# A change to a kernel

A Trainium2 kernel in raw Bass. Each change is traced through the code before it is run; then its result is given, and at the end why.

## The inputs

The reference program's inputs, by name, type and shape:

~~~text
L0_attn_x: float32 [8, 512, 128]
L0_attn_alpha: float32 []
L0_attn_Wq: float32 [128, 128]
L0_attn_bq: float32 [128]
L0_attn_Wk: float32 [128, 128]
L0_attn_bk: float32 [128]
L0_attn_Wv: float32 [128, 128]
L0_attn_bv: float32 [128]
L0_attn_W_o: float32 [16, 8, 8]
L0_attn_Wfc: float32 [128, 128]
L0_attn_bfc: float32 [128]
L0_ffn_router_w: float32 [8, 128]
L0_ffn_expert_bias: float32 [8]
L0_ffn_w1: float32 [8, 256, 128]
L0_ffn_w3: float32 [8, 256, 128]
L0_ffn_w2: float32 [8, 128, 256]
L0_ffn_sw1: float32 [2, 256, 128]
L0_ffn_sw3: float32 [2, 256, 128]
L0_ffn_sw2: float32 [2, 128, 256]
L1_attn_Wq: float32 [128, 128]
L1_attn_Wk: float32 [128, 128]
L1_attn_Wv: float32 [128, 128]
L1_attn_Wo: float32 [128, 128]
L1_ffn_w_g: float32 [8, 128]
L1_ffn_c_fc: float32 [8, 128, 512]
L1_ffn_c_proj: float32 [8, 512, 128]
~~~

## The kernel

This version passes the check below. Parts that the changes do not touch are left out, as marked.

~~~python
from contextlib import ExitStack
import concourse.bass as bass
from concourse import mybir
ALU = mybir.AluOpType
ACT = mybir.ActivationFunctionType
AX = mybir.AxisListType
F32 = mybir.dt.float32
F32R = mybir.dt.float32r
BF16 = mybir.dt.bfloat16
I32 = mybir.dt.int32
P = 128
B, S, D = 8, 512, 128
TOK = B * S
TPC = S // P
TILES = TOK // P
H, HD = 16, 8
E = 8
NSH = 2
HID0, HID1 = 256, 512
HB0, HB1 = HID0 // P, HID1 // P
U0, U1 = NSH + E, E
CAP = int(1.25 * TOK * 2 / E)
EPS = 1e-5
NEG = -1e30
WIN = 2 * P
HALO = 64
INV_SQRT = 1.0 / float(HD) ** 0.5
CLAMP = 2e6
FAR = float(2 ** 21)
def macaron(nc, x, alpha, w_qkv0, bias_rows0, wo0, wo0_t, wfc0, router0, expert_bias, up0, down0,
            w_qkv1, wo1, router1, up1, down1, out, stop_after=99):
    ctx = ExitStack()
    with ctx:
        def sb(name, shape, dt=F32, stack=ctx):
            return stack.enter_context(nc.sbuf_tensor(name, shape, dt))
        def sem(name):
            return ctx.enter_context(nc.semaphore(name))
        ps = ctx.enter_context(nc.psum_tensor("ps", [P, 8, 512], F32))
        X = sb("X", [P, TILES, D])
        XT = sb("XT", [P, TOK])
        up1_hi = sb("up1_hi", [P, U1, HID1], F32R)
        up1_lo = sb("up1_lo", [P, U1, HID1], F32R)
        dn1 = sb("dn1", [P, U1, HB1, D])
        ident = sb("ident", [P, P])
        ident_b = sb("ident_b", [P, P], BF16)
        before = sb("before", [P, P], BF16)
        ones_b = sb("ones_b", [P, P], BF16)
        ones_f = sb("ones_f", [P, P])
        half_neg = sb("half_neg", [P, TPC])
        rw = [sb("rw0", [P, E]), sb("rw1", [P, E])]
        ebias = sb("ebias", [P, 2, E])
# ... lines 52 to 84 left out
        ENGINES = 4
        def barrier(eng, k):
            eng.drain().then_inc(bar, 1)
            eng.wait_ge(bar, ENGINES * (k + 1))
        def tiles_of(c):
            return X[:, bass.ds(TPC * c, TPC), :]
        def norm_stats_vector(eng, s, i, c):
            eng.drain()
            for t in range(TPC):
                eng.bn_stats(bn[:, t, :], X[:, bass.ds(TPC * c + t, 1), :].rearrange("p a d -> p (a d)"))
            eng.drain()
            for t in range(TPC):
                eng.bn_aggr(mv[:, t, :], bn[:, t, :])
            eng.drain()
            eng.tensor_scalar(var_eps[:, :], mv[:, :, 1], EPS, None, ALU.add).then_inc(s["var_ready"], 1)
        def norm_apply_vector(eng, s, i, c):
            eng.wait_ge(s["rstd_ready"], i + 1)
            eng.wait_ge(s["tr_done"], i + 1)
            for t in range(TPC):
                last = eng.tensor_scalar(xn[:, t, :], X[:, bass.ds(TPC * c + t, 1), :].rearrange("p a d -> p (a d)"),
                                         mv[:, t, 0:1], rstd[:, t:t + 1], ALU.subtract, ALU.mult)
            last.then_inc(s["xn_ready"], 1)
        def norm_logits_vector(eng, s, i, c, lay):
            eng.wait_ge(s["lg_done"], i + 1)
            lg = ps[:, 7, 0:TPC * E].rearrange("p (t e) -> p t e", e=E)
            dst = logits[:, bass.ds(TPC * c, TPC), :]
            eng.tensor_tensor(dst, lg, ebias[:, lay, :].unsqueeze(1).to_broadcast([P, TPC, E]),
                              ALU.add).then_inc(s["lg_copied"], 1)
        def norm_gpsimd(eng, s, i):
            eng.wait_ge(s["var_ready"], i + 1)
            eng.tensor_tensor(rstd[:, :], var_eps[:, :], half_neg[:, :], ALU.pow).then_inc(s["rstd_ready"], 1)
        def norm_turn_tensor(eng, s, i, bank=6):
            eng.wait_ge(s["xn_ready"], i + 1)
            eng.wait_ge(s["xt_copied"], 2 * i + 2)
            for t in range(TPC):
                last = eng.transpose(ps[:, bank, t * P:(t + 1) * P], xn[:, t, :], ident[:, :])
            last.then_inc(s["tr_done"], 1)
        def norm_logits_tensor(eng, s, i, lay):
            eng.wait_ge(s["xt_copied"], 2 * i + 4)
            eng.wait_ge(s["lg_copied"], i + 1)
            for t in range(TPC):
                last = eng.matmul(ps[:, 7, t * E:(t + 1) * E], xT_c[:, t * P:(t + 1) * P], rw[lay][:, :],
                                  start=True, stop=True)
            last.then_inc(s["lg_done"], 1)
        def norm_scalar(eng, s, i, c, lay, bank=6):
            eng.wait_ge(s["tr_done"], i + 2)
            if lay is not None:
                eng.wait_ge(s["lg_copied"], i + 1)
            eng.activation(xT_c[:, :], ps[:, bank, :], ACT.Copy).then_inc(s["xt_copied"], 1)
            eng.activation(XT[:, bass.ds(c * S, S)], ps[:, bank, :], ACT.Copy).then_inc(s["xt_copied"], 1)
        def norm_credits_tensor(eng, s):
            eng.sem_inc(s["tr_done"], 1)
        def norm_credits_scalar(eng, s):
            eng.sem_inc(s["xt_copied"], 2)
        def norm_credits_vector(eng, s, lay):
            if lay is not None:
                eng.sem_inc(s["lg_copied"], 1)
        def norm_vector(eng, s, i, c, lay):
            norm_stats_vector(eng, s, i, c)
            norm_apply_vector(eng, s, i, c)
            if lay is not None:
                norm_logits_vector(eng, s, i, c, lay)
        def norm_tensor(eng, s, i, lay):
            norm_turn_tensor(eng, s, i)
            if lay is not None:
                norm_logits_tensor(eng, s, i, lay)
        def last_chunk(c):
            return (c + (B - 1)) % B
        def ffn_shape(lay):
            return (U0, HB0, 2, 2) if lay == 0 else (U1, HB1, 1, 4)
        def split_gpsimd(eng, s, XS, i, c):
            eng.wait_ge(s["xs_free"], i + 1)
            hi = XS[:, bass.ds((i % 2) * 2 * S, S)]
            lo = XS[:, bass.ds((i % 2) * 2 * S + S, S)]
            xt = XT[:, bass.ds(c * S, S)]
            eng.tensor_copy(hi, xt)
            eng.drain()
            eng.tensor_tensor(lo, xt, hi.bitcast(F32), ALU.subtract).then_inc(s["split_done"], 1)
        def ffn_tensor(eng, s, lay, XS, hT, w_hi, w_lo, dn, nxt):
            U, HB, G, RING = ffn_shape(lay)
# ... lines 165 to 203 left out
        def ffn_scalar(eng, s, lay, act_out, nxt):
            U, HB, G, RING = ffn_shape(lay)
# ... lines 206 to 220 left out
        def ffn_vector(eng, s, lay, act_out, hT, acc, nxt):
            U, HB, G, RING = ffn_shape(lay)
# ... lines 223 to 261 left out
        def ffn_gpsimd(eng, s, XS, nxt):
            split_gpsimd(eng, s, XS, 0, 0)
            with eng.Fori(0, B) as c:
                if nxt != "end":
                    norm_gpsimd(eng, s, c)
                split_gpsimd(eng, s, XS, c + 1, (c + 1) % B)
            if nxt != "end":
                norm_gpsimd(eng, s, B)
        def route_vector(eng, buf, n, lay):
            work, oh, oh_b, m, ex, pr, rank, tot, cum, incr = buf
            def be(a):
                return a.unsqueeze(2).to_broadcast([P, TILES, E])
# ... lines 274 to 332 left out
        def route_scalar(eng, buf, n):
            ex = buf[4]
            eng.wait_ge(step, n + 2)
            eng.activation(ex[:, 1, :], ex[:, 0, :], ACT.Exp).then_inc(step, 1)
        def route_tensor(eng, buf, n, lay):
            oh_b = buf[2]
            if lay == 1:
                eng.wait_ge(step, n + 3)
                rhs = oh_b[:, :, :, :].rearrange("p k e t -> p (k e t)")
                eng.matmul(ps[:, 0, :], before[:, :], rhs, start=True, stop=True)
                eng.matmul(ps[:, 1, :], ones_b[:, :], rhs, start=True, stop=True).then_inc(step, 1)
        ROUTE_STEPS = [3, 4]
        def route_buffers(stack, phase):
            def b(name, shape, dt=F32):
                return sb(f"{phase}_{name}", shape, dt, stack)
            return [b("r_work", [P, 3, TILES, E]), b("r_oh", [P, 2, TILES, E]), b("r_ohb", [P, 2, E, TILES], BF16),
                    b("r_m", [P, 3, TILES]), b("r_ex", [P, 3, TILES]), b("r_pr", [P, 2, TILES]),
                    b("r_rank", [P, 2, TILES, E]), b("r_tot", [P, E, 2, TILES]), b("r_cum", [P, E, 2 * TILES]), incr]
# ... lines 351 to 353 left out
        def run(name, body):
            with nc.Block() as block:
                body(block)
        OUT = 7
        def project_tensor(eng, s, c, lay, xa):
            eng.wait_ge(s["xs_ready"], c + 1)
            for t in range(TPC):
                last = eng.matmul(ps[:, t, 0:3 * D], xa[:, t * P:(t + 1) * P], qkv_w[lay][:, :],
                                  start=True, stop=True)
            last.then_inc(s["pj_done"], 1)
        def tail_steps(s, lay, rows_of, on, oT, rden):
            def turn_out_tensor(eng, n, t):
                eng.wait_ge(s["ot_copied"], TPC * n)
                eng.wait_ge(s["on_ready"], TPC * n + t)
                for g in range(4):
                    last = eng.transpose(ps[:, OUT, g * P:(g + 1) * P], rows_of(t, g), ident[:, :])
                last.then_inc(s["on_tr"], 1)
            def divide_vector(eng, n, t):
                eng.wait_ge(s["on_tr"], TPC * n + t + 1)
                v = ps[:, OUT, :].rearrange("p (h r) -> p h r", r=32)
                eng.reciprocal(rden, v[:, :, HD])
                eng.drain()
                eng.tensor_tensor(on[:, t, :].rearrange("p (h d) -> p h d", d=HD), v[:, :, 0:HD],
                                  rden.unsqueeze(2).to_broadcast([P, H, HD]), ALU.mult).then_inc(s["on_ready"], 1)
            def turn_back_tensor(eng, n):
                eng.wait_ge(s["on_ready"], TPC * (n + 1))
                for t in range(TPC):
                    last = eng.transpose(ps[:, OUT, t * P:(t + 1) * P], on[:, t, :], ident[:, :])
                last.then_inc(s["oT_tr"], 1)
            def copy_back_scalar(eng, n):
                eng.wait_ge(s["oT_tr"], n)
                eng.activation(oT[:, :], ps[:, OUT, :], ACT.Copy).then_inc(s["oT_ready"], 1)
            def project_out_tensor(eng, n):
                eng.wait_ge(s["oT_ready"], n)
                for t in range(TPC):
                    last = eng.matmul(ps[:, OUT, t * P:(t + 1) * P], oT[:, t * P:(t + 1) * P], out_w[lay][:, :],
                                      start=True, stop=True)
                last.then_inc(s["o_done"], 1)
            def residual_vector(eng, n, chunk):
                eng.wait_ge(s["o_done"], n)
                x_c = tiles_of(chunk)
                eng.tensor_tensor(x_c, x_c, ps[:, OUT, :].rearrange("p (t d) -> p t d", d=D),
                                  ALU.add).then_inc(s["x_added"], 1)
            return (turn_out_tensor, divide_vector, turn_back_tensor, copy_back_scalar, project_out_tensor,
                    residual_vector)
        r0 = ExitStack()
        bq_s, bk, bv, bfc = (sb(n, [P, D], F32, r0) for n in ("bq_s", "bk", "bv", "bfc"))
# ... lines 401 to 405 left out
        with ExitStack() as st:
# ... lines 407 to 415 left out
            def body(block):
                s = sems["P"]
                @block.sync
                def _(eng):
# ... lines 420 to 423 left out
                    eng.dma_start(ebias[:, 0, :], expert_bias.to_broadcast([P, E])).then_inc(load["small"], 16)
                    eng.dma_start(alpha_s[:, :], alpha.to_broadcast([P, 1])).then_inc(load["small"], 16)
                    for n, dst in enumerate((bq_s, bk, bv, bfc)):
                        eng.dma_start(dst[:, :], bias_rows0[n:n + 1, :].to_broadcast([P, D])).then_inc(load["small"], 16)
                    eng.wait_ge(consts_ready, 1)
                    for h in range(H):
                        eng.dma_start(wo_t[h * HD:(h + 1) * HD, h * HD:(h + 1) * HD], wo0_t[h]).then_inc(load["small"], 16)
                    eng.dma_start(stage[:, :], up0).then_inc(load["up0"], 16)
                    eng.dma_start(dn0[:, :, :, :], down0).then_inc(load["rest"], 16)
# ... lines 433 to 479 left out
                def _(eng):
                    for c in range(B):
                        eng.wait_ge(s["tr_done"], c + 1)
                        eng.activation(XT[:, c * S:(c + 1) * S], ps[:, c % 6, :], ACT.Copy).then_inc(s["xt_copied"], 1)
                    eng.wait_ge(load["up0"], 16)
                    eng.activation(up0_hi[:, :, :].rearrange("p u n -> p (u n)"), stage[:, :],
                                   ACT.Copy).then_inc(s["split_done"], 1)
                    eng.wait_ge(step, 1)
                    eng.activation(out_w[0][:, :], ps[:, 6, 0:D], ACT.Copy)
                    barrier(eng, 0)
                @block.vector
                def _(eng):
                    eng.wait_ge(load["x"], 16)
                    for c in range(B):
# ... lines 494 to 500 left out
                        eng.tensor_scalar(var_0[:, tiles[0]:tiles[0] + TPC], mv_0[:, tiles[0]:tiles[0] + TPC, 1], EPS,
                                          None, ALU.add).then_inc(s["var_ready"], 1)
                    for c in range(B):
                        eng.wait_ge(s["rstd_ready"], c + 1)
# ... lines 505 to 520 left out
        def ffn_phase(name, lay, nxt):
# ... lines 522 to 525 left out
            U, HB, G, RING = ffn_shape(lay)
            load_number = 2 if name == "F1b" else 1
            w_hi, w_lo, dn = (up0_hi, up0_lo, dn0) if lay == 0 else (up1_hi, up1_lo, dn1)
            with ExitStack() as st:
                XS = sb(f"{name}_xs", [P, 2 * 2 * S], F32R, st)
# ... lines 531 to 533 left out
                with ExitStack() as st2:
                    buf = route_buffers(st2, name)
                    route_done = sem(f"{name}_route_done")
                    def body_r(block):
# ... lines 538 to 541 left out
                            def _(eng):
                                eng.wait_ge(bar, ENGINES * b0)
                                eng.dma_start(w_raw[:, :], up1).then_inc(load["up1"], 16)
                                eng.dma_start(dn1[:, :, :, :], down1).then_inc(load["dn1"], 16)
                            @block.gpsimd
                            def _(eng):
                                eng.wait_ge(up1_top, load_number)
                                eng.tensor_tensor(w_rest, w_raw[:, :], w_top.bitcast(F32),
                                                  ALU.subtract).then_inc(up1_split, 1)
                        @block.vector
                        def _(eng):
                            route_vector(eng, buf, n0, lay)
                            eng.drain().then_inc(route_done, 1)
                            eng.wait_ge(route_done, 3)
                        @block.scalar
                        def _(eng):
                            route_scalar(eng, buf, n0)
                            if lay == 1:
                                eng.wait_ge(load["up1"], 16 * load_number)
                                eng.activation(w_top, w_raw[:, :], ACT.Copy).then_inc(up1_top, 1)
                            eng.drain().then_inc(route_done, 1)
                            eng.wait_ge(route_done, 3)
                        @block.tensor
                        def _(eng):
                            route_tensor(eng, buf, n0, lay)
                            if lay == 1:
                                eng.wait_ge(load["dn1"], 16 * load_number)
                                eng.wait_ge(up1_split, load_number)
                            eng.drain().then_inc(route_done, 1)
                            eng.wait_ge(route_done, 3)
# ... lines 572 to 574 left out
                    def _(eng):
                        ffn_tensor(eng, s, lay, XS, hT, w_hi, w_lo, dn, nxt)
                        barrier(eng, b0)
                    @block.scalar
                    def _(eng):
                        ffn_scalar(eng, s, lay, act_out, nxt)
                        barrier(eng, b0)
                    @block.vector
                    def _(eng):
                        ffn_vector(eng, s, lay, act_out, hT, acc, nxt)
                        barrier(eng, b0)
                    @block.gpsimd
                    def _(eng):
                        ffn_gpsimd(eng, s, XS, nxt)
                        barrier(eng, b0)
                run(name, body)
        def window(t):
            lo, hi = max(0, t * P - HALO), min(S, t * P - HALO + WIN)
            return lo, hi, lo - (t * P - HALO), hi - (t * P - HALO)
        def unit_head(u, r, b):
            return 2 * (u // 2) + r, 2 * (u % 2) + b
        def bank_of(t, side):
            return ((0, 1), (4, 5))[t % 2][side]
        def attn0():
            name, lay, nxt = "A0", 0, 0
            UNITS = 4 * TPC
            MR, PR = 3, 4
            VB = TPC + 1
            s = sems[name]
            b0, n0 = state["bar"], state["step"]
            state["bar"] += 1
            state["step"] += 5
            with ExitStack() as st:
                def ab(n, shape, dt=F32):
                    return sb(f"{name}_{n}", shape, dt, st)
                QA = ab("QA", [P, TPC, H, 32], F32R)
                KA = ab("KA", [P, TPC, H, 32], F32R)
                VA = ab("VA", [P, VB, H, 32])
                QT = ab("QT", [P, 4, S], F32R)
                KT = ab("KT", [P, 4, S], F32R)
                M = ab("M", [P, MR, 2, 2, WIN])
                OT = ab("OT", [P, TPC, S])
                nmax = ab("nmax", [P, MR, 2, 2])
                rden = ab("rden", [P, H])
                PT = dn1[:, :, :, :].rearrange("p u b d -> p (u b d)").rearrange("p (n k q) -> p n k q", n=PR, k=2)
                qs = M[:, 0].rearrange("p b r w -> p (b r w)").rearrange("p (a t d) -> p a t d", a=2, t=TPC)
                xa = M[:, 1, 0].rearrange("p r w -> p (r w)")
                (turn_out_tensor, divide_vector, turn_back_tensor, copy_back_scalar, project_out_tensor,
                 residual_vector) = tail_steps(s, lay, lambda t, g: OT[:, t, g * P:(g + 1) * P], xn, xT_c, rden[:, :])
                dist = OT[:, 0:2, :].rearrange("p a q -> p (a q)").rearrange("p (a w) -> p a w", w=WIN)
                dist_i = OT[:, 2, 0:WIN].bitcast(I32)
                mask = ab("mask", [P, WIN])
                pad_ready = sem("A0_pad_ready")
                def older(c):
                    return (c + (B - 2)) % B
                def blocks(t):
                    _, _, w0, w1 = window(t)
                    return (w0, P), (P, w1)
                def copy_turned(eng, c, n, k, done):
                    k0, k1 = blocks(n // 4)[k]
                    eng.wait_ge(s["pt_done"], c * UNITS + n + 1)
                    if n >= PR:
                        eng.wait_ge(s["pv_done"], c * (UNITS // 2) + (n - PR) // 2 + 1)
                    dst, src = PT[0:k1 - k0, n % PR, k, :], ps[0:k1 - k0, 4 + k, :]
                    if k == 0:
                        eng.activation(dst, src, ACT.Copy).then_inc(done, 1)
                    else:
                        eng.tensor_copy(dst, src).then_inc(done, 1)
                def copy_out(eng, c, t):
                    eng.wait_ge(s["pv_done"], c * (UNITS // 2) + 2 * t + 2)
                    eng.activation(OT[:, t, :], ps[:, 6 + t % 2, :], ACT.Copy).then_inc(s["ot_copied"], 1)
                def body(block):
                    @block.gpsimd
# ... lines 648 to 660 left out
                        norm_gpsimd(eng, s, B + 1)
                        barrier(eng, b0)
                    @block.scalar
                    def _(eng):
                        norm_credits_scalar(eng, s)
                        eng.preload_act_table(ACT.Exp)
                        eng.activation(col[:, 17:18], alpha_s[:, :], ACT.Exp, scale=-1.0).then_inc(step, 1)
                        eng.wait_ge(step, n0 + 3)
                        eng.activation(col[:, 22:23], ps[:, 0, 0:1], ACT.Exp, scale=-1.0).then_inc(step, 1)
                        def chunk(c, first):
                            eng.activation(xa[:, :], XT[:, bass.ds(c * S, S)], ACT.Copy).then_inc(s["xs_ready"], 1)
                            for t in range(TPC):
                                eng.wait_ge(s["qk_tr"], 2 * (c * TPC + t) + 1)
                                eng.activation(QT[:, :, t * P:(t + 1) * P],
                                               ps[:, bank_of(t, 0), :].rearrange("p (g q) -> p g q", g=4),
                                               ACT.Copy).then_inc(s["q_copied"], 1)
                            norm_scalar(eng, s, c, older(c), nxt)
                            for n in range(UNITS + 2):
                                if n >= 2:
                                    copy_turned(eng, c, n - 2, 0, s["pa_copied"])
                                if n < UNITS:
                                    _, _, w0, w1 = window(n // 4)
                                    eng.wait_ge(s["m_ready"], c * UNITS + n + 1)
                                    for b in range(2):
                                        for r in range(2):
                                            m = M[:, n % MR, b, r, w0:w1]
                                            last = eng.activation(m, m, ACT.Exp, scale=-1.0,
                                                                  bias=nmax[:, n % MR, b, r:r + 1])
                                    last.then_inc(s["exp_done"], 1)
                                if n == 4 and not first:
                                    copy_back_scalar(eng, c)
                                if n >= 7 and (n - 7) % 4 == 0:
                                    copy_out(eng, c, (n - 7) // 4)
                            copy_out(eng, c, TPC - 1)
                        chunk(0, True)
                        with eng.Fori(1, B) as c:
                            chunk(c, False)
                        copy_back_scalar(eng, B)
                        norm_scalar(eng, s, B, B - 2, nxt)
                        norm_scalar(eng, s, B + 1, B - 1, nxt)
                        barrier(eng, b0)
                    @block.vector
                    def _(eng):
                        norm_credits_vector(eng, s, nxt)
                        eng.sem_inc(s["on_ready"], TPC)
                        def bias_vector(eng, chunk):
                            x_c = tiles_of(chunk)
                            eng.tensor_tensor(x_c, x_c, bfc[:, :].unsqueeze(1).to_broadcast([P, TPC, D]), ALU.add)
# ... lines 709 to 742 left out
                        def chunk(c, first):
                            norm_stats_vector(eng, s, c, older(c))
                            eng.wait_ge(s["pj_done"], c + 1)
                            pj = ps[:, 0:4, :]
                            eng.scalar_tensor_tensor(out=qs[:, 0], in0=pj[:, :, 0:D], scalar=INV_SQRT,
                                                     in1=bq_s[:, :].unsqueeze(1).to_broadcast([P, TPC, D]),
                                                     op0=ALU.mult, op1=ALU.add)
                            eng.tensor_tensor(qs[:, 1], pj[:, :, D:2 * D],
                                              bk[:, :].unsqueeze(1).to_broadcast([P, TPC, D]), ALU.add)
                            for v, m in ((pj[:, 1:TPC, 2 * D:3 * D], VA[:, 1:TPC, :, 0:HD]),
                                         (ps[0:HALO, TPC, 0:2 * D].rearrange("p (t d) -> p t d", d=D),
                                          VA[0:HALO, 0:VB:VB - 1, :, 0:HD])):
                                rows, nb = v.shape[0], v.shape[1]
                                eng.tensor_tensor(m, v.rearrange("p t (h d) -> p t h d", d=HD),
                                                  bv[0:rows, :].rearrange("p (h d) -> p h d", d=HD).unsqueeze(1)
                                                  .to_broadcast([rows, nb, H, HD]), ALU.add)
                            norm_apply_vector(eng, s, c, older(c))
                            eng.drain()
                            q3 = qs[:, 0].rearrange("p t (h d) -> p (t h) d", d=HD)
                            k3 = qs[:, 1].rearrange("p t (h d) -> p (t h) d", d=HD)
                            qa = QA[:, :, :, :].rearrange("p t h r -> p (t h) r")
                            ka = KA[:, :, :, :].rearrange("p t h r -> p (t h) r")
                            eng.tensor_copy(qa[:, :, 0:HD], q3)
                            eng.tensor_copy(qa[:, :, HD:2 * HD], q3)
                            eng.tensor_copy(ka[:, :, 0:HD], k3)
                            eng.tensor_copy(ka[:, :, 2 * HD:3 * HD], k3)
                            eng.drain()
                            eng.tensor_tensor(qa[:, :, 2 * HD:3 * HD], q3, qa[:, :, 0:HD].bitcast(F32), ALU.subtract)
                            eng.tensor_tensor(ka[:, :, HD:2 * HD], k3, ka[:, :, 0:HD].bitcast(F32), ALU.subtract)
                            eng.drain().then_inc(s["asm_done"], 1)
                            for t in range(TPC):
                                eng.wait_ge(s["qk_tr"], 2 * (c * TPC + t) + 2)
                                eng.tensor_copy(KT[:, :, t * P:(t + 1) * P],
                                                ps[:, bank_of(t, 1), :].rearrange("p (g q) -> p g q", g=4))\
                                    .then_inc(s["k_copied"], 1)
                            norm_logits_vector(eng, s, c, older(c), nxt)
                            for n in range(UNITS + 2):
                                if n < UNITS:
                                    _, _, w0, w1 = window(n // 4)
                                    eng.wait_ge(s["sc_done"], c * UNITS + n + 1)
                                    if n >= MR:
                                        eng.wait_ge(s["pt_done"], c * UNITS + n - MR + 1)
                                    eng.sem_inc(s["unit_begun"], 1)
                                    for b in range(2):
                                        for r in range(2):
                                            last = eng.tensor_tensor_reduce(
                                                M[:, n % MR, b, r, w0:w1],
                                                ps[:, 2 * (n % 2) + b, r * WIN + w0:r * WIN + w1], mask[:, w0:w1],
                                                -1.0, 3e38, ALU.add, ALU.min, nmax[:, n % MR, b, r:r + 1])
                                    last.then_inc(s["m_ready"], 1)
                                if n >= 2:
                                    copy_turned(eng, c, n - 2, 1, s["pb_copied"])
                                if not first:
                                    if n < TPC:
                                        divide_vector(eng, c, n)
                                    if n == TPC:
                                        bias_vector(eng, last_chunk(c))
                                    if n == TPC + 2:
                                        residual_vector(eng, c, last_chunk(c))
# ... lines 802 to 813 left out
                    def _(eng):
# ... lines 815 to 820 left out
                        def scores(n):
                            t, u = n // 4, n % 4
                            lo, hi, w0, w1 = window(t)
                            for r in range(2):
                                for b in range(2):
                                    g, j = unit_head(u, r, b)
                                    last = eng.matmul(ps[:, 2 * (n % 2) + b, r * WIN + w0:r * WIN + w1],
                                                      QT[32 * j:32 * j + 24, g, t * P:(t + 1) * P],
                                                      KT[32 * j:32 * j + 24, g, lo:hi], start=True, stop=True)
                            return last
                        def turn(n):
                            whole_first = sorted(enumerate(blocks(n // 4)), key=lambda b: b[1][0] - b[1][1])
                            for k, (k0, k1) in whole_first:
                                for b in range(2):
                                    for r in range(2):
                                        i = 2 * b + r
                                        last = eng.transpose(ps[0:k1 - k0, 4 + k, i * P:(i + 1) * P],
                                                             M[:, n % MR, b, r, k0:k1], ident[:, :])
                            return last
                        def outputs(d):
                            t = d // 2
                            for r in range(2):
                                for k in range(2):
                                    for n in (2 * d, 2 * d + 1):
                                        for b in range(2):
                                            g, j = unit_head(n % 4, r, b)
                                            i = 2 * b + r
                                            last = eng.matmul(ps[32 * j:32 * j + 32, 6 + t % 2, g * P:(g + 1) * P],
                                                              VA[:, t + k, 4 * g + j, :],
                                                              PT[:, n % PR, k, i * P:(i + 1) * P], start=(k == 0),
                                                              stop=(k == 1), skip_group_check=True)
                            return last
                        def weigh(eng, c, d):
                            eng.wait_ge(s["pa_copied"], c * UNITS + 2 * d + 2)
                            eng.wait_ge(s["pb_copied"], c * UNITS + 2 * d + 2)
                            if d >= 4 and d % 2 == 0:
                                eng.wait_ge(s["ot_copied"], c * TPC + d // 2 - 1)
                            outputs(d).then_inc(s["pv_done"], 1)
                        def chunk(c, first):
                            eng.wait_ge(s["xs_ready"], c + 1)
                            for t in range(TPC):
                                eng.matmul(ps[:, t, 0:2 * D], xa[:, t * P:(t + 1) * P], qkv_w[lay][:, 0:2 * D],
                                           start=True, stop=True)
                            for m in range(VB):
                                k0, k1 = max(m * P - HALO, 0), min(m * P + HALO, S)
                                dst = ps[:, m, 2 * D:3 * D] if k1 - k0 == P else ps[0:HALO, TPC, (m > 0) * D:(m > 0) * D + D]
                                last = eng.matmul(dst, xa[:, k0:k1], qkv_w[lay][:, 2 * D:3 * D], start=True, stop=True)
                            last.then_inc(s["pj_done"], 1)
                            eng.wait_ge(s["asm_done"], c + 1)
                            for t in range(TPC):
                                for side, src in enumerate((QA, KA)):
                                    for g in range(4):
                                        last = eng.transpose(
                                            ps[:, bank_of(t, side), g * P:(g + 1) * P],
                                            src[:, t, 4 * g:4 * g + 4, :].rearrange("p h r -> p (h r)").bitcast(F32),
                                            ident[:, :])
                                    last.then_inc(s["qk_tr"], 1)
                                if t == 1:
                                    norm_turn_tensor(eng, s, c)
                                    eng.wait_ge(s["q_copied"], c * TPC + 2)
                                    eng.wait_ge(s["k_copied"], c * TPC + 2)
                            norm_logits_tensor(eng, s, c, nxt)
                            eng.wait_ge(s["q_copied"], TPC * (c + 1))
                            eng.wait_ge(s["k_copied"], TPC * (c + 1))
                            for n in range(UNITS + 2):
                                if n < UNITS:
                                    if n >= 2:
                                        eng.wait_ge(s["m_ready"], c * UNITS + n - 1)
                                    scores(n).then_inc(s["sc_done"], 1)
                                if n >= 2:
                                    eng.wait_ge(s["exp_done"], c * UNITS + n - 1)
                                    if n >= 3:
                                        eng.wait_ge(s["pa_copied"], c * UNITS + n - 2)
                                        eng.wait_ge(s["pb_copied"], c * UNITS + n - 2)
                                    turn(n - 2).then_inc(s["pt_done"], 1)
                                if not first:
                                    if n == 0:
                                        eng.wait_ge(s["lg_copied"], c + 2)
                                    if n < TPC:
                                        turn_out_tensor(eng, c, n)
                                    if n == TPC:
                                        turn_back_tensor(eng, c)
                                    if n == TPC + 1:
                                        project_out_tensor(eng, c)
                                    if n == TPC + 4:
                                        eng.wait_ge(s["x_added"], c)
                                if n >= 4 and n % 2 == 0:
                                    weigh(eng, c, (n - 4) // 2)
                            weigh(eng, c, UNITS // 2 - 1)
# ... lines 910 to 921 left out
        def attn1():
# ... lines 923 to 926 left out
            GR = H // 2
            UR, YR = 4, 6
            SETS = H // 4
            D_BANK = (6, 0, 1, 2)
            TWO = 4
            NM = 4 * H
            with ExitStack() as st:
                def ab(n, shape, dt=F32):
                    return sb(f"{name}_{n}", shape, dt, st)
                xa = ab("xa", [P, S])
                v_new = ab("v_new", [P, TPC, D])
                rden = ab("rden", [P, H])
                VA = ab("VA", [P, TPC, H, 32])
                QT = ab("QT", [P, GR, S], F32R)
                KT = ab("KT", [P, GR, S], F32R)
                OT = ab("OT", [P, SETS, S])
                Um = ab("U", [P, UR, TPC, S])
                Y = ab("Y", [P, YR - 2, TPC, S])
                y_more = dn1[:, :, :, :].rearrange("p u b d -> p (u b d)").rearrange("p (n t q) -> p n t q", n=2, t=TPC)
                def y_slot(h):
                    n = h % YR
                    return Y[:, n] if n < YR - 2 else y_more[:, n - (YR - 2)]
                def tiles_scalar(h):
                    return h + min(h, TWO)
                def tiles_vector(h):
                    return TPC * h - tiles_scalar(h)
                def flat(a):
                    return a.rearrange("p t q -> p (t q)")
                QA = up1_hi[:, :, :].rearrange("p u n -> p (u n)").rearrange("p (h r) -> p h r", r=64)
                KA = up1_lo[:, :, :].rearrange("p u n -> p (u n)").rearrange("p (h r) -> p h r", r=64)
# ... lines 957 to 962 left out
                ACT_TURNS = (7,)
                def pair_of(i):
                    return ((4, 5), (0, 1), (2, 3))[i % 3]
                def turned(i):
                    b = pair_of(i)[0]
                    return ps[:, b:b + 2, :].rearrange("p b (g q) -> p (b g) q", q=P)
                def rows_vector(eng, k):
# ... lines 970 to 1010 left out
                    def numbers(i0, i1, a):
                        return nrm[:, i0:i1, a, :].rearrange("p n h -> p h n")
                    def place(dst, part):
                        return dst[:, :, 32:38].rearrange("p h (n r) -> p h n r", r=3)[:, :, :, part]
                    eng.tensor_copy(QA[:, :, 24:25], numbers(0, 1, 0))
# ... lines 1016 to 1028 left out
                    for i in range(2 * TPC):
                        if i not in ACT_TURNS:
                            t, dst = i // 2, (QT, KT)[i % 2]
                            eng.wait_ge(s["qk_tr"], 2 * TPC * k + i + 1)
                            eng.tensor_copy(dst[:, :, t * P:(t + 1) * P], turned(i)).then_inc(s["turned_vector"], 1)
                def rows_scalar(eng, k):
                    for i in ACT_TURNS:
                        t, dst = i // 2, (QT, KT)[i % 2]
                        eng.wait_ge(s["qk_tr"], 2 * TPC * k + i + 1)
                        eng.activation(dst[:, :, t * P:(t + 1) * P], turned(i), ACT.Copy).then_inc(s["turned_scalar"], 1)
                def wait_turned(eng, k, i):
                    before_i = len([j for j in ACT_TURNS if j <= i])
                    if i in ACT_TURNS:
                        eng.wait_ge(s["turned_scalar"], len(ACT_TURNS) * k + before_i)
                    else:
                        eng.wait_ge(s["turned_vector"], (2 * TPC - len(ACT_TURNS)) * k + i + 1 - before_i)
                def rows_tensor(eng, k, between):
# ... lines 1046 to 1059 left out
                    wait_turned(eng, k, 2 * TPC - 1)
                def input_scalar(eng, k, chunk):
                    eng.activation(xa[:, :], XT[:, bass.ds(chunk * S, S)], ACT.Copy).then_inc(s["xs_ready"], 1)
                def out_copy_vector(eng, c, g):
                    eng.wait_ge(s["pvh_done"], c * (H // 2) + 2 * g + 3)
                    eng.tensor_copy(OT[:, g, :], ps[:, OUT, :]).then_inc(s["ot_copied"], 1)
                (turn_out_tensor, divide_vector, turn_back_tensor, copy_back_scalar, project_out_tensor,
                 residual_vector) = tail_steps(s, lay, lambda t, g: OT[:, g, t * P:(t + 1) * P], on, xa, rden[:, :])
                def body(block):
# ... lines 1069 to 1081 left out
                        def main(c, first):
                            for h in range(H):
                                if h == 2 and not first:
                                    norm_gpsimd(eng, s, c)
                                eng.wait_ge(s["s_ready"], c * H + h + 1)
                                eng.tensor_tensor(flat(y_slot(h)), flat(y_slot(h)), flat(Um[:, h % UR]),
                                                  ALU.add).then_inc(s["t_ready"], 1)
# ... lines 1089 to 1098 left out
                            def relu(h):
                                if h < H:
                                    eng.wait_ge(s["t_ready"], c * H + h + 1)
                                    eng.wait_ge(s["g_done"], c * NM + max(4 * h, 1))
                                    for kt in range(2 if h < TWO else 1):
                                        if kt == 1:
                                            eng.wait_ge(s["g_done"], c * NM + 4 * h + 1)
                                        eng.activation(Um[:, h % UR, kt, :], ps[:, D_BANK[kt], :],
                                                       ACT.Relu).then_inc(s["dp_scalar"], 1)
# ... lines 1108 to 1151 left out
                    def _(eng):
# ... lines 1153 to 1156 left out
                        eng.sem_inc(s["on_ready"], TPC)
                        def main(c, first):
                            for h in range(H):
                                eng.wait_ge(s["t_ready"], c * H + h + 1)
                                def relu(kt):
                                    eng.wait_ge(s["g_done"], c * NM + 4 * h + kt)
                                    eng.tensor_scalar(Um[:, h % UR, kt, :], ps[:, D_BANK[kt], :], 0.0, None,
                                                      ALU.max).then_inc(s["dp_vector"], 1)
                                def scale(kt):
                                    m = 4 * h + kt
                                    eng.wait_ge(s["g_done"], c * NM + m + 1)
                                    mine = 2 if h < TWO else 1
                                    if kt < mine:
                                        eng.wait_ge(s["dp_scalar"], c * tiles_scalar(H) + tiles_scalar(h) + kt + 1)
                                    else:
                                        eng.wait_ge(s["dp_vector"],
                                                    c * tiles_vector(H) + tiles_vector(h) + kt + 1 - mine)
                                    eng.scalar_tensor_tensor(out=Um[:, h % UR, kt, :], in0=ps[:, 3 + m % 3, :],
                                                             scalar=CLAMP, in1=Um[:, h % UR, kt, :], op0=ALU.min,
                                                             op1=ALU.mult).then_inc(s["u_ready"], 1)
# ... lines 1177 to 1214 left out
                        def out_copy_last(n):
                            eng.wait_ge(s["pvh_done"], n * (H // 2) + 1)
                            eng.tensor_copy(OT[:, SETS - 1, :], ps[:, OUT, :]).then_inc(s["ot_copied"], 1)
                        eng.wait_ge(pad_ready, 1)
                        rows_vector(eng, 0)
# ... lines 1220 to 1229 left out
                    def _(eng):
# ... lines 1231 to 1235 left out
                        def outputs(c, pair, kt):
                            if kt == 0:
                                eng.wait_ge(s["y_exp"], c * H + 2 * pair + 2)
                                if pair % 2 == 0 and pair > 0:
                                    eng.wait_ge(s["ot_copied"], c * SETS + pair // 2)
                            for h in (2 * pair, 2 * pair + 1):
                                j = 32 * (h % 4)
                                last = eng.matmul(ps[j:j + 32, OUT, :], VA[:, kt, h, :], y_slot(h)[:, kt, :],
                                                  start=(kt == 0), stop=(kt == TPC - 1))
                            if kt == TPC - 1:
                                last.then_inc(s["pvh_done"], 1)
                        def last_outputs(n):
                            eng.wait_ge(s["y_exp"], n * H)
                            for kt in range(TPC):
                                for h in (H - 2, H - 1):
                                    j = 32 * (h % 4)
                                    last = eng.matmul(ps[j:j + 32, OUT, :], VA[:, kt, h, :], y_slot(h)[:, kt, :],
                                                      start=(kt == 0), stop=(kt == TPC - 1))
                            last.then_inc(s["pvh_done"], 1)
                        def main(c, first):
                            def difference(h, kt):
                                if h == H:
                                    return
                                theirs = 2 if h - 1 < TWO else 1
                                if h > 0 and kt < theirs:
                                    eng.wait_ge(s["dp_scalar"], c * tiles_scalar(H) + tiles_scalar(h - 1) + kt + 1)
                                elif h > 0:
                                    eng.wait_ge(s["dp_vector"],
                                                c * tiles_vector(H) + tiles_vector(h - 1) + kt + 1 - theirs)
                                r = 64 * (h % 2)
                                eng.matmul(ps[:, D_BANK[kt], :], KT[r:r + 28, h // 2, kt * P:(kt + 1) * P],
                                           QT[r:r + 28, h // 2, :], start=True, stop=True)
# ... lines 1268 to 1318 left out
        phases = [("F0a", lambda: ffn_phase("F0a", 0, None)), ("A0", lambda: attn0()),
                  ("F0b", lambda: ffn_phase("F0b", 0, 1)), ("F1a", lambda: ffn_phase("F1a", 1, None)),
                  ("A1", lambda: attn1()), ("F1b", lambda: ffn_phase("F1b", 1, "end"))]
        for n, (name, f) in enumerate(phases):
            if n >= stop_after:
                break
            f()
            if name == "F0b":
                r0.close()
        if stop_after < 3:
            r0.close()
        with nc.Block() as block:
            @block.sync
            def _(eng):
                eng.wait_ge(bar, ENGINES * state["bar"])
                eng.dma_start(out, X[:, :, :]).then_inc(stored, 16)
                eng.wait_ge(stored, 16)
def kernel(stop_after=99, **inputs):
    import numpy as np
# ... lines 1338 to 1340 left out
    E_, HID_ = 8, 256
    def up_pair(w1, w3):
        w = np.stack([w1, w3], 1).reshape(w1.shape[0], 2, 2, 128, 128)
        return w.transpose(4, 0, 2, 1, 3).reshape(128, -1)
# ... lines 1345 to 1367 left out
    for name, v in arrays.items():
        v = np.ascontiguousarray(v)
        feed[f"in_{name}"] = v
        args.append(nc.dram_tensor(f"in_{name}", v.shape, mybir.dt.from_np(v.dtype), kind="ExternalInput").ap())
    out = nc.dram_tensor("out_x", (128, 32, 128), mybir.dt.float32, kind="ExternalOutput").ap()
# ... lines 1373 to 1376 left out
~~~

## The check

Each version is built for the chip and then run in the instruction-level simulator with its race detector on. The run must end, and the outputs must be finite and agree with the reference within bounds. A version can fail by a data race, a semaphore race, a deadlock, NaN or inf, wrong values, a read of memory that it has not written, or a refusal by the build. The simulator fills memory that was never written with NaN and refuses most reads of bytes that still belong to an earlier tile.

## Change 1, to the kernel above

~~~diff
--- before.py
+++ after.py
@@ -38,8 +38,6 @@
         ps = ctx.enter_context(nc.psum_tensor("ps", [P, 8, 512], F32))
         X = sb("X", [P, TILES, D])
         XT = sb("XT", [P, TOK])
-        up1_hi = sb("up1_hi", [P, U1, HID1], F32R)
-        up1_lo = sb("up1_lo", [P, U1, HID1], F32R)
         dn1 = sb("dn1", [P, U1, HB1, D])
         ident = sb("ident", [P, P])
         ident_b = sb("ident_b", [P, P], BF16)
@@ -594,7 +592,7 @@
         def unit_head(u, r, b):
             return 2 * (u // 2) + r, 2 * (u % 2) + b
         def bank_of(t, side):
-            return ((0, 1), (4, 5))[t % 2][side]
+            return ((0, 1), (2, 3))[t % 2][side]
         def attn0():
             name, lay, nxt = "A0", 0, 0
             UNITS = 4 * TPC
@@ -617,8 +615,8 @@
                 nmax = ab("nmax", [P, MR, 2, 2])
                 rden = ab("rden", [P, H])
                 PT = dn1[:, :, :, :].rearrange("p u b d -> p (u b d)").rearrange("p (n k q) -> p n k q", n=PR, k=2)
+                xa = ab("xa", [P, S])
                 qs = M[:, 0].rearrange("p b r w -> p (b r w)").rearrange("p (a t d) -> p a t d", a=2, t=TPC)
-                xa = M[:, 1, 0].rearrange("p r w -> p (r w)")
                 (turn_out_tensor, divide_vector, turn_back_tensor, copy_back_scalar, project_out_tensor,
                  residual_vector) = tail_steps(s, lay, lambda t, g: OT[:, t, g * P:(g + 1) * P], xn, xT_c, rden[:, :])
                 dist = OT[:, 0:2, :].rearrange("p a q -> p (a q)").rearrange("p (a w) -> p a w", w=WIN)
@@ -667,8 +665,10 @@
                         eng.activation(col[:, 17:18], alpha_s[:, :], ACT.Exp, scale=-1.0).then_inc(step, 1)
                         eng.wait_ge(step, n0 + 3)
                         eng.activation(col[:, 22:23], ps[:, 0, 0:1], ACT.Exp, scale=-1.0).then_inc(step, 1)
+                        def input_scalar(eng, chunk):
+                            eng.activation(xa[:, :], XT[:, bass.ds(chunk * S, S)], ACT.Copy).then_inc(s["xs_ready"], 1)
+                        input_scalar(eng, 0)
                         def chunk(c, first):
-                            eng.activation(xa[:, :], XT[:, bass.ds(c * S, S)], ACT.Copy).then_inc(s["xs_ready"], 1)
                             for t in range(TPC):
                                 eng.wait_ge(s["qk_tr"], 2 * (c * TPC + t) + 1)
                                 eng.activation(QT[:, :, t * P:(t + 1) * P],
@@ -689,6 +689,8 @@
                                     last.then_inc(s["exp_done"], 1)
                                 if n == 4 and not first:
                                     copy_back_scalar(eng, c)
+                                if n == 10:
+                                    input_scalar(eng, (c + 1) % B)
                                 if n >= 7 and (n - 7) % 4 == 0:
                                     copy_out(eng, c, (n - 7) // 4)
                             copy_out(eng, c, TPC - 1)
@@ -750,7 +752,7 @@
                             eng.tensor_tensor(qs[:, 1], pj[:, :, D:2 * D],
                                               bk[:, :].unsqueeze(1).to_broadcast([P, TPC, D]), ALU.add)
                             for v, m in ((pj[:, 1:TPC, 2 * D:3 * D], VA[:, 1:TPC, :, 0:HD]),
-                                         (ps[0:HALO, TPC, 0:2 * D].rearrange("p (t d) -> p t d", d=D),
+                                         (ps[0:HALO, 0, 2 * D:4 * D].rearrange("p (t d) -> p t d", d=D),
                                           VA[0:HALO, 0:VB:VB - 1, :, 0:HD])):
                                 rows, nb = v.shape[0], v.shape[1]
                                 eng.tensor_tensor(m, v.rearrange("p t (h d) -> p t h d", d=HD),
@@ -856,16 +858,18 @@
                             if d >= 4 and d % 2 == 0:
                                 eng.wait_ge(s["ot_copied"], c * TPC + d // 2 - 1)
                             outputs(d).then_inc(s["pv_done"], 1)
-                        def chunk(c, first):
-                            eng.wait_ge(s["xs_ready"], c + 1)
+                        def project(k):
+                            eng.wait_ge(s["xs_ready"], k + 1)
                             for t in range(TPC):
                                 eng.matmul(ps[:, t, 0:2 * D], xa[:, t * P:(t + 1) * P], qkv_w[lay][:, 0:2 * D],
                                            start=True, stop=True)
                             for m in range(VB):
                                 k0, k1 = max(m * P - HALO, 0), min(m * P + HALO, S)
-                                dst = ps[:, m, 2 * D:3 * D] if k1 - k0 == P else ps[0:HALO, TPC, (m > 0) * D:(m > 0) * D + D]
+                                dst = ps[0:k1 - k0, m % TPC, (2 + m // TPC) * D:(3 + m // TPC) * D]
                                 last = eng.matmul(dst, xa[:, k0:k1], qkv_w[lay][:, 2 * D:3 * D], start=True, stop=True)
                             last.then_inc(s["pj_done"], 1)
+                        project(0)
+                        def chunk(c, first):
                             eng.wait_ge(s["asm_done"], c + 1)
                             for t in range(TPC):
                                 for side, src in enumerate((QA, KA)):
@@ -876,6 +880,8 @@
                                             ident[:, :])
                                     last.then_inc(s["qk_tr"], 1)
                                 if t == 1:
+                                    if not first:
+                                        eng.wait_ge(s["ot_copied"], c * TPC)
                                     norm_turn_tensor(eng, s, c)
                                     eng.wait_ge(s["q_copied"], c * TPC + 2)
                                     eng.wait_ge(s["k_copied"], c * TPC + 2)
@@ -893,6 +899,9 @@
                                         eng.wait_ge(s["pa_copied"], c * UNITS + n - 2)
                                         eng.wait_ge(s["pb_copied"], c * UNITS + n - 2)
                                     turn(n - 2).then_inc(s["pt_done"], 1)
+                                if n == UNITS:
+                                    eng.wait_ge(s["m_ready"], (c + 1) * UNITS)
+                                    project(c + 1)
                                 if not first:
                                     if n == 0:
                                         eng.wait_ge(s["lg_copied"], c + 2)
@@ -1325,6 +1334,8 @@
             f()
             if name == "F0b":
                 r0.close()
+                up1_hi = sb("up1_hi", [P, U1, HID1], F32R)
+                up1_lo = sb("up1_lo", [P, U1, HID1], F32R)
         if stop_after < 3:
             r0.close()
         with nc.Block() as block:
~~~

### Trace

1. Hunks, in the diff's order.
   - `up1_hi` and `up1_lo` leave the top of `macaron`.
   - `bank_of` sends odd `t` to banks 2 and 3 instead of 4 and 5.
   - In `attn0`, `xa` becomes its own [128, 512] buffer instead of `M[:, 1, 0]`.
   - Scalar: `input_scalar(eng, 0)` runs once, then `n == 10` of each chunk loads the next chunk and increments `xs_ready`.
   - Vector: the two 64-row V blocks are read from bank 0, columns 256:512.
   - Tensor: `project(k)` leaves the chunk head. `project(0)` runs first, and `project(c + 1)` runs at `n == UNITS` after an `m_ready` wait.
   - Tensor: an `ot_copied` wait precedes `norm_turn_tensor` for later chunks.
   - `up1_hi` and `up1_lo` are allocated after `r0.close()` following F0b.

2. The late weights: are they named before they exist? `ffn_phase("F1a", 1, ...)` evaluates `up1_hi` when called, after F0b's iteration has bound it, and `attn1` follows. Both are written through F1a's load and `w_top` path. Where `w_top` is built is left out, so nothing is concluded from it. The removed tensors take 2 * 8 * 512 * 4 = 32 KiB per partition out of A0 and `xa` adds 2 KiB, so A0 has more room.

3. PSUM layout of `project`. For m = 0, `k1 - k0` = 64, bank 0, columns 256:384. For m = 1..3 it is 128, banks 1..3, columns 256:384. For m = 4 it is 64, bank 0, columns 384:512. The q and k products take columns 0:256 of banks 0..3. The vector operand `ps[0:HALO, 0, 2 * D:4 * D]` with t = 0, 1 maps to `VA[0:HALO, 0:VB:VB - 1]`, blocks 0 and 4. Each matmul is a single `start=True, stop=True` on disjoint columns; the Trainium skill's PSUM page says a start clears bits and not data, so no finished product is lost.

4. `bank_of`: can the transposes overwrite unread projections or unread turns? Banks 0..3 are rewritten only after `asm_done >= c + 1`, which follows every vector read of `pj`. At t = 2, banks 0 and 1 are reused after `q_copied` and `k_copied` reach 4c + 2, meaning t = 0 and 1 are copied. That also covers banks 2 and 3 for t = 3. Scores wait for all four copies. Closed.

5. `project(c + 1)` against the scores of chunk c: it waits `m_ready >= 16(c + 1)`, and the increment for n = 15 follows the vector's last read of banks 2 and 3. In the same iteration `turn(14)` uses banks 4 and 5. Disjoint.

6. `xa` reuse. At n = 10 of chunk c, scalar has waited `m_ready >= 16c + 11`. That depends on scores of chunk c, which PE issues after `project(c)`; the Trainium skill's TensorE page states that matmuls complete in program order. So the reads of `xa` are over. `xs_ready` counts: 1 from the prologue, c + 2 from n = 10 of chunk c. `project(c + 1)` waits for c + 2, so c = 0 needs 2 and c = 7 needs 9, both supplied. The ninth projection reads chunk 0 and is never consumed. XT source: chunk c = 0 reads XT[1], c = 6 reads XT[7]; `norm_scalar` at chunk 0 writes XT[6] and at chunk 1 writes XT[7], as before the loads in the old order too (chunk 7 was read after both).

7. Banks 6 and 7 at `norm_turn_tensor`: formerly `xs_ready` implied that scalar had finished `copy_out(c, 3)` of the earlier chunk. The new `ot_copied >= 4c` stands for that. For c = 1 it needs 4, all copies of chunk 0; the logits in bank 7 come later in PE order. No deadlock: `weigh(eng, c, 7)` precedes the next chunk on PE, and `copy_out` waits only for it.

8. The old chunk-head projection also made `pj_done` a statement that PE had finished everything of the previous chunk. Which consumers leaned on it? Vector waits `eng.wait_ge(s["pj_done"], c + 1)` and then writes `qs` (all of `M[:, 0]`) and `VA`. Now `pj_done` = c + 2 is raised at n = 16 of chunk c, before `turn(15)`, `weigh(6)` and `weigh(7)`.

9. `M[:, 0]`: `turn(15)` reads slot 15 % 3 = 0 at n = 17, after `project(c + 1)`. Can vector's new `qs` land first? At n = 17 vector runs `copy_turned(eng, c, 15, 1, ...)`, which waits `pt_done >= 16c + 16`, raised by `turn(15)`. Exp of unit 15 precedes that turn through `exp_done`. Closed.

10. `VA`: who still reads it? `outputs(6)` and `outputs(7)` have t = 3 and take `VA[:, t + k, ...]`, blocks 3 and 4. In PE order at chunk c: n = 16 gives `turn(14)`, `project(c + 1)`, then `weigh(eng, c, 6)`; n = 17 gives `turn(15)`; after the loop comes `weigh(eng, c, 7)`.
    Vector at the end of chunk c waits in `copy_turned` for `pv_done >= 8c + (15 - 4) // 2 + 1` = 8c + 6, which covers d = 0..5 only. It then raises `pb_copied` to 16c + 16, exactly what `weigh(7)` waits for. So `outputs(7)` can begin only after vector's last copy.

11. Does anything hold vector before its next `VA` write? Next chunk: `norm_stats_vector` holds only drains, `bn_stats`, `bn_aggr` and an increment; drains cover vector alone. `pj_done >= c + 2` is met by `project(c + 1)`, before `weigh(7)`. The `qs` writes have no wait. Then the loop writes `VA[:, 1:TPC, :, 0:HD]` (block 3 included) and `VA[0:HALO, 0:VB:VB - 1, :, 0:HD]` (block 4). The `rstd_ready` and `tr_done` waits come later, in `norm_apply_vector`. No printed wait by vector names `pv_done` for d = 7 or `ot_copied`. With c = 0: `pv_done` 6 is guaranteed, 8 is needed. The write and the read of blocks 3 and 4 are unordered. Vector lines after the residual call are left out; the verdict rests on the printed ones.

12. Does another chain close it? The new `ot_copied` wait is on PE, not vector. `asm_done` and `qk_tr` follow the `VA` write. None does.

13. Weighing: layout, banks, `xa`, counts and `M` slot 0 hold. The one fault is a write-after-read on `VA`, from the move of `project(c + 1)` ahead of the last weighings; it exists at every chunk boundary whatever the timing. If the overlap corrupted values it would also give wrong numbers, but the race detector should meet the unordered pair first. The forecast is a data race at the boundary of chunks 0 and 1.

Verdict before the run: it fails with a data race (chance of passing: 7 in 100).

### Result

The version failed with a data race.

~~~text
RaceCondition: Single-core race (core 0)
WRITE(A0_VA) without proper synchronization with prior op READ(A0_VA) which is PE instruction #2065, but this WRITE is only synchronized with PE instructions through #2064.
Prior Instruction I-2865 :  PE Matmult wait:S[A0_pb_copied]>=16 out=[dt.float32@ps_set+3840:[[4096, 32], [1, 128]]] in=[dt.float32@dn1_set+2048:[[4096, 128], [1, 128]], dt.float32@A0_VA_set+1792:[[2560, 128], [1, 32]]] start_tensor_calc=True stop_tensor_calc=False tile_size=(128, 32) tile_position=(0, 0) 
Current Instruction I-2050 : DVE TensorTensor out=[dt.float32@A0_VA_set+512:[[2560, 128], [32, 48], [1, 8]]] in=[dt.float32@ps_set+768:[[4096, 128], [512, 3], [1, 128]], dt.float32@bv_set:[[128, 128], [0, 3], [1, 128]]] op=AluOpType.add 
~~~

## Trying a fix

Steps 10 and 11 found it. The message's read, `A0_VA_set+1792` under `A0_pb_copied` >= 16, is the first matmul of chunk 0's `outputs(7)`, block 3, head 8; the write at +512 fills blocks 1 to 3. Vector needs `pv_done` at 8c first.

~~~diff
--- before.py
+++ after.py
@@ -752,4 +752,6 @@
                             eng.tensor_tensor(qs[:, 1], pj[:, :, D:2 * D],
                                               bk[:, :].unsqueeze(1).to_broadcast([P, TPC, D]), ALU.add)
+                            if not first:
+                                eng.wait_ge(s["pv_done"], c * (UNITS // 2))
                             for v, m in ((pj[:, 1:TPC, 2 * D:3 * D], VA[:, 1:TPC, :, 0:HD]),
                                          (ps[0:HALO, 0, 2 * D:4 * D].rearrange("p (t d) -> p t d", d=D),
~~~

Each chunk raises `pv_done` eight times, so 8c covers `outputs(7)` of the chunk before, and both `VA` writes follow the wait. Its `pa_copied` and `pb_copied` waits need only copies already issued, so no circle forms. The next increment needs the new chunk's `pb_copied`, which is ordered after the wait. No space is added. What remains is a second fault in left-out lines, such as the vector setup or the late weights' placement. Chance of passing: 88 in 100.

The patched version passed the check.

The pass confirms that waiting for `pv_done` at 8c closes the `VA` conflict and ends; the patched version was not run on a chip. It cures the fault, but holds `norm_apply_vector` and the query and key assembly behind `outputs(7)`. The V adds could instead stand, with the wait, just before the `asm_done` drain. "copies already issued" is false for `pa_copied`: scalar's copy of unit 15 may still be outstanding, yet needs nothing from vector's next chunk.

## Why change 1 failed

The rule, from the Trainium skill's architecture overview, is that engines run in parallel and unsynchronised access to one memory is a real hazard. Before the change, PE projected at the chunk head, after `weigh(7)` in its own order, so vector's `pj_done` wait also covered the last `VA` reads. A chip could read overwritten V (not run).

The trace in hindsight. The forecast was right. Step 11 decided it, with step 10's finding that `weigh(7)` starts only after vector's last copy. In PE order `weigh(6)` precedes `turn(15)`, and vector waits for that turn through `pt_done`, so the only `VA` reads left open are those of `outputs(7)`. The patched version's pass is consistent with the closures of banks, `xa` and `M` slot 0 in steps 4 to 9. Step 2 leaves `w_top` open because its lines are left out.

To carry over. When a step that raises a semaphore is moved ahead of reads that its own engine used to finish first, list every buffer whose reuse relied on that semaphore, here `pj_done` for `VA`, and find another wait covering the last read of each.
